# A change to a kernel

A Trainium2 kernel in raw Bass. Each change is traced through the code before it is run; then its result is given, and at the end why.

## The reference

~~~python
import numpy as np
import jax
import jax.numpy as jnp
def _softmax(x, axis=-1):
    return jax.nn.softmax(x, axis=axis)
def _gelu(x):
    return jax.nn.gelu(x, approximate=True)
def _silu(x):
    return jax.nn.silu(x)
def _sigmoid(x):
    return jax.nn.sigmoid(x)
def _layernorm(x, axis=-1, eps=1e-5):
    m = jnp.mean(x, axis=axis, keepdims=True)
    v = jnp.var(x, axis=axis, keepdims=True)
    return (x - m) / jnp.sqrt(v + eps)
def _scatter_add(tgt, idx, src, axis=0):
    return tgt.at[idx].add(src)
def _segment_sum(src, seg, n):
    return jax.ops.segment_sum(src, seg, n)
kernel_name = 'mk_adj_preln_d1_adj_256_5315cd'
def setup_inputs(seed: int = 0):
    np.random.seed(seed)
    _w = jnp.asarray
    def _rec_inputs():
        import jax
        import jax.numpy as jnp
        _gk = jax.random.key(seed)
        x = -0.0005207 + 1.001 * jax.random.normal(jax.random.fold_in(_gk, 1), (8192, 256), jnp.float32)
        _a = jax.random.bernoulli(jax.random.fold_in(_gk, 2), 0.00390625, (8192, 8192))
        adj = _a.astype(jnp.int32)
        return x, adj
    x, adj = _rec_inputs()
    def _L0_gnn_setup():
        import jax, jax.numpy as jnp
        import numpy as np
        N, F_IN, F_OUT = (8192, 256, 256)
        ALPHA = 0.2
        NEG = -9000000000000000.0
        key = jax.random.key(seed)
        k1, k2, k3, k4, k5 = jax.random.split(key, 5)
        h = jax.random.normal(k1, (N, F_IN), dtype=jnp.float32)
        adj = jax.random.randint(k2, (N, N), 0, 2, dtype=jnp.int32)
        W_w = jax.random.normal(k3, (F_IN, F_OUT), dtype=jnp.float32) / np.sqrt(F_IN)
        W_b = jax.random.normal(k4, (F_OUT,), dtype=jnp.float32) * 0.01
        a = jax.random.normal(k5, (2 * F_OUT, 1), dtype=jnp.float32) / np.sqrt(2 * F_OUT)
        return {'h': h, 'adj': adj, 'W_w': W_w, 'W_b': W_b, 'a': a}
    _L0_gnn_all = _L0_gnn_setup()
    _L0_gnn_in = {k: v for k, v in _L0_gnn_all.items() if k in ('W_w', 'W_b', 'a', )}
    del _L0_gnn_all
    return {
        "x": x,
        "adj": adj,
        "L0_gnn_W_w": _L0_gnn_in["W_w"],
        "L0_gnn_W_b": _L0_gnn_in["W_b"],
        "L0_gnn_a": _L0_gnn_in["a"],
    }
def reference(x, adj, L0_gnn_W_w, L0_gnn_W_b, L0_gnn_a):
    import jax
    import jax.numpy as jnp
    def _L0_gnn_ref(h, adj, W_w, W_b, a):
        import jax, jax.numpy as jnp
        import numpy as np
        N, F_IN, F_OUT = (8192, 256, 256)
        ALPHA = 0.2
        NEG = -9000000000000000.0
        Wh = h @ W_w + W_b
        a1 = a[:F_OUT, 0]
        a2 = a[F_OUT:, 0]
        e = jax.nn.leaky_relu((Wh @ a1)[:, None] + (Wh @ a2)[None, :], negative_slope=ALPHA)
        attention = jnp.where(adj > 0, e, NEG)
        attention = jax.nn.softmax(attention, axis=1)
        h_prime = attention @ Wh
        return h_prime
    h = jnp.maximum(_layernorm(x, axis=-1), 0.0)
    x = x + _L0_gnn_ref(h, adj, L0_gnn_W_w, L0_gnn_W_b, L0_gnn_a)
    return x
_drawn_inputs = setup_inputs
def setup_inputs(seed=0):
    import zlib
    import numpy as np
    out = dict(_drawn_inputs(seed))
    spreads = {}
    factors = {'L0_gnn_W_b': 6.633}
    for name, (base, spread) in spreads.items():
        noise = np.random.default_rng([zlib.crc32(name.encode()), seed]).standard_normal(out[name].shape)
        drawn = base * np.exp(spread * noise) if base else spread * noise
        out[name] = jnp.asarray(drawn.astype(out[name].dtype))
    for name, factor in factors.items():
        out[name] = (out[name] * factor).astype(out[name].dtype)
    return out
~~~

## The kernel

This version passes the check below. Lines that stand in the diff are not repeated here, as marked.

~~~python
import concourse.bass as bass
from concourse import mybir
from contextlib import ExitStack
F32 = mybir.dt.float32
# ... lines 5 to 10 stand in the diff
RMAX = bass.bass_isa.ReduceOp.max
RADD = bass.bass_isa.ReduceOp.add
P = 128
QP = 32
NQ = P // QP
SLOPE = 0.2
# ... lines 17 to 51 stand in the diff
            return ctx.enter_context(nc.sbuf_tensor(name, shape, dt))
# ... lines 53 to 83 stand in the diff
        mv = small[:, 96:128].rearrange("p (n v) -> p n v", n=XG)
        rstd = small[:, 128:192]
        shift = small[:, 192:256]
        ones = small[:, 256:384]
        mean_hi = small[:, 384:512].bitcast(F16)
# ... lines 89 to 95 stand in the diff
        acc = ctx.enter_context(nc.psum_tensor("acc", [P, M, 512], F32))
        ps_hT = [acc[:, 0, :], acc[:, 1, :]]
        ps_wh = [acc[:, 2, :], acc[:, 3, :]]
        ps_tot = acc[:, 4, :]
        s_par = sem("params_loaded")
        s_x = [sem(f"x_loaded{k}") for k in range(NB // XG)]
        s_nat = [sem(f"adj_loaded{k}") for k in range(NAT)]
        s_qst = sem("q_stored")
        s_q = sem("q_loaded")
        s_xr = [sem(f"x_rows_loaded{k}") for k in range(2)]
        s_out = [sem(f"out_stored{k}") for k in range(2)]
        s_ident = sem("ident_step")
        s_wsq = sem("w_squares_in_partition")
        s_wsq_all = sem("w_squares_summed")
        s_wnorm = sem("w_norm_ready")
        s_var = sem("variance_ready")
        s_std = sem("std_ready")
        s_norm = sem("norm_factors_ready")
        s_ext = sem("extremes_ready")
# ... lines 115 to 121 stand in the diff
        s_chain = sem("vector_chain")
        s_bn = sem("bn_step")
        s_h = sem("h_ready")
        s_ht = sem("h_transposed")
        s_hT = sem("hT_ready")
# ... lines 127 to 141 stand in the diff
            for k in range(KF):
                sp.dma_start(Wx[:, k, 0:F], W_w[k * P:(k + 1) * P, :]).then_inc(s_par, 16)
# ... lines 144 to 159 stand in the diff
                sp.dma_start(out_rows[s, half], xr[:, half]).then_inc(s_out[half], 16)
# ... lines 161 to 196 stand in the diff
            for half in range(2):
                sp.wait_ge(s_out[half], 16 * NS)
        @block.gpsimd
        def _(pool):
            nc.gpsimd.memset(ident[:, :], 0.0).then_inc(s_ident, 1)
            pool.wait_ge(s_ident, 1)
            nc.gpsimd.affine_select(out=ident[:, :], in_=ident[:, :], compare_op=ALU.not_equal, fill=1.0, base=0,
                                    pattern=[[-1, P]], channel_multiplier=1).then_inc(s_ident, 1)
            pool.wait_ge(s_wsq, 1)
            nc.gpsimd.partition_all_reduce(sc[:, 1:2], sc[:, 0:1], P, RADD).then_inc(s_wsq_all, 1)
            def add_wh(b, k, first):
                pool.wait_ge(s_wh, b + 1)
                if first:
                    nc.gpsimd.tensor_copy(wh_sum[:, k, :], wh[:, b, :]).then_inc(s_sum, 1)
                else:
                    pool.wait_ge(s_sum, b - 1)
                    nc.gpsimd.tensor_tensor(wh_sum[:, k, :], wh_sum[:, k, :], wh[:, b, :], ALU.add).then_inc(s_sum, 1)
            for k in range(2):
                add_wh(k, k, True)
            with pool.Fori(1, NB // 2) as pair:
                for k in range(2):
                    add_wh(2 * pair + k, k, False)
            pool.wait_ge(s_ext, 1)
            nc.gpsimd.partition_all_reduce(top[:, :], ext[:, :], P, RMAX).then_inc(s_top, 1)
        @block.scalar
        def _(act):
            act.wait_ge(s_par, 16 * (KF + 3))
            nc.scalar.activation(h, Wx[:, :, 0:F], ACT.Square, accum_out=sc[:, 0:1]).then_inc(s_wsq, 1)
            act.wait_ge(s_wsq_all, 1)
            nc.scalar.activation(sc[:, 2:3], sc[:, 1:2], ACT.Sqrt, scale=float(F)).then_inc(s_wnorm, 1)
            def std(k):
                act.wait_ge(s_var, k + 1)
                v = rstd[:, k * XG:(k + 1) * XG]
                nc.scalar.activation(v, v, ACT.Sqrt).then_inc(s_std, 1)
            std(0)
            act.wait_ge(s_norm, 1)
            def normalise(b, k, first):
                if not first:
                    act.wait_ge(s_ht, b - 1)
                nc.scalar.activation(h[:, k, :], x_in[:, b, :], ACT.Relu, scale=rstd[:, bass.ds(b, 1)],
                                     bias=shift[:, bass.ds(b, 1)]).then_inc(s_h, 1)
            def copy_hT(b, k, first):
                act.wait_ge(s_ht, b + 1)
                if not first:
                    act.wait_ge(s_whp, b - 1)
                nc.scalar.copy(hT[:, k, :], ps_hT[k][:, 0:F]).then_inc(s_hT, 1)
            normalise(0, 0, True)
            normalise(1, 1, True)
            copy_hT(0, 0, True)
            normalise(2, 0, False)
            copy_hT(1, 1, True)
            def pairs(lo, hi):
                with act.Fori(lo, hi) as pair:
                    for k in range(2):
                        normalise(2 * pair + k + 1, (k + 1) % 2, False)
                        copy_hT(2 * pair + k, k, False)
            at_pair = 1
            for k in range(1, NB // XG):
                turn = k * XG // 2
                pairs(at_pair, turn - 2)
                std(k)
                pairs(turn - 2, turn - 1)
                act.wait_ge(s_norm, k + 1)
                at_pair = turn - 1
            pairs(at_pair, NB // 2 - 1)
# ... lines 262 to 321 stand in the diff
            def step(ins):
                steps[0] += 1
                ins.then_inc(s_chain, 1)
                dve.wait_ge(s_chain, steps[0])
            dve.wait_ge(s_par, 16 * (KF + 3))
            dve.wait_ge(s_wsq, 1)
            for k in range(KF):
                for n in range(2):
                    step(nc.vector.tensor_tensor_reduce(out=prod, in0=Wx[:, k, 0:F], in1=a_row[:, n, :],
                                                        scale=1.0, scalar=0.0, op0=ALU.mult, op1=ALU.add,
                                                        accum_out=Wx[:, k, F + n:F + n + 1]))
            for n in range(2):
                step(nc.vector.tensor_tensor_reduce(out=prod, in0=bias[:, 0:F], in1=a_row[:, n, :],
                                                    scale=1.0, scalar=0.0, op0=ALU.mult, op1=ALU.add,
                                                    accum_out=bias[:, F + n:F + n + 1]))
            step(nc.vector.memset(ones, 1.0))
            step(nc.vector.memset(tiny[:, :], TINY))
            step(nc.vector.memset(mean[:, :], 0.0))
            step(nc.vector.tensor_reduce(sc[:, 3:4], bias[:, 0:F], AX.X, ALU.max, apply_absolute_value=True))
            def stats(b, n):
                nc.vector.bn_stats(st[:, n, :], x_in[:, b, :]).then_inc(s_bn, 1)
            def norm(k):
                cols = slice(k * XG, (k + 1) * XG)
                dve.wait_ge(s_bn, (k + 1) * XG)
                for n in range(XG):
                    ins = nc.vector.bn_aggr(mv[:, n, :], st[:, n, :])
                step(ins)
                nc.vector.tensor_scalar(rstd[:, cols], mv[:, :, 1], EPS, None, ALU.add).then_inc(s_var, 1)
                dve.wait_ge(s_std, k + 1)
                step(nc.vector.reciprocal(rstd[:, cols], rstd[:, cols]))
                ins = nc.vector.scalar_tensor_tensor(out=shift[:, cols], in0=mv[:, :, 0], scalar=-1.0, in1=rstd[:, cols],
                                                     op0=ALU.mult, op1=ALU.mult)
                ins.then_inc(s_norm, 1)
                dve.wait_ge(s_norm, k + 1)
            def add_bias(b, k):
                dve.wait_ge(s_whp, b + 1)
                nc.vector.tensor_tensor(wh_s_t[:, b, :], ps_wh[k][:, 0:F2], bias[:, :], ALU.add).then_inc(s_wh, 1)
            dve.wait_ge(s_x[0], 16 * NQ)
            for n in range(XG):
                stats(n, n)
            norm(0)
            for k in range(NB // XG):
                first, half, last = k * XG // 2, (2 * k + 1) * XG // 4, (k + 1) * XG // 2
                more = k + 1 < NB // XG
                if more:
                    dve.wait_ge(s_x[k + 1], 16 * NQ)
                for pair in range(first, half):
                    for n in range(2):
                        add_bias(2 * pair + n, n)
                    if more:
                        for n in range(4 * (pair - first), 4 * (pair - first) + 4):
                            stats((k + 1) * XG + n, n)
                if more:
                    norm(k + 1)
                with dve.Fori(half, last) as pair:
# ... lines 377 to 395 stand in the diff
            step(nc.vector.tensor_scalar(z_j[:, :], z_j[:, :], top[:, 1:2], None, ALU.subtract))
            step(nc.vector.tensor_scalar(t_j[:, :], t_j[:, :], top[:, 1:2], None, ALU.add))
            nc.vector.tensor_scalar(sc[:, 5:6], top[:, 0:1], top[:, 1:2], None, ALU.add).then_inc(s_zt, 1)
            step(nc.vector.memset(s_in, 1.0))
# ... lines 400 to 417 stand in the diff
            nc.vector.tensor_copy(mean[0:1, 0:F], mean_hi[0:1, :])
            nc.vector.tensor_copy(mean[0:1, F:F1], sc[0:1, 8:9])
# ... lines 420 to 438 stand in the diff
                dve.wait_ge(s_xr[half], 16 * s + 16)
                nc.vector.reciprocal(rden[:, lo:lo + H], acc[:, lo:lo + H, F]).then_inc(s_rden, 1)
                dve.wait_ge(s_rden, 2 * s + (half + 1))
# ... lines 442 to 467 stand in the diff
        def _(pe):
            pe.wait_ge(s_ident, 2)
            def transpose_h(b, k, first):
                pe.wait_ge(s_h, b + 1)
                if not first:
                    pe.wait_ge(s_hT, b - 1)
                for c in range(KF):
                    ins = nc.tensor.transpose(ps_hT[k][:, c * P:(c + 1) * P], h[:, k, c * P:(c + 1) * P], ident)
                ins.then_inc(s_ht, 1)
            def project(b, k, first):
                pe.wait_ge(s_hT, b + 1)
                if not first:
                    pe.wait_ge(s_wh, b - 1)
                for c in range(KF):
                    ins = nc.tensor.matmul(ps_wh[k][:, 0:F2], hT[:, k, c * P:(c + 1) * P], Wx[:, c, :],
                                           start=(c == 0), stop=(c == KF - 1))
                ins.then_inc(s_whp, 1)
            transpose_h(0, 0, True)
            transpose_h(1, 1, True)
            project(0, 0, True)
            transpose_h(2, 0, False)
            project(1, 1, True)
            with pe.Fori(1, NB // 2 - 1) as pair:
                for k in range(2):
                    transpose_h(2 * pair + k + 1, (k + 1) % 2, False)
                    project(2 * pair + k, k, False)
            transpose_h(NB - 1, 1, False)
            project(NB - 2, 0, False)
            project(NB - 1, 1, False)
            pe.wait_ge(s_sum, NB)
            for k in range(2):
# ... lines 499 to 539 stand in the diff
_INS = ["x", "adj", "L0_gnn_W_w", "L0_gnn_W_b", "L0_gnn_a"]
def kernel(**inputs):
    import numpy as np
    import concourse.bacc as bacc
    from concourse.bass_utils import run_bass_kernel_spmd
    nc = bacc.Bacc("TRN2", target_bir_lowering=False, num_devices=1)
    arrays, args = {}, []
    for name in _INS:
        arr = np.ascontiguousarray(inputs[name])
        arrays[f"in_{name}"] = arr
        args.append(nc.dram_tensor(f"in_{name}", arr.shape, mybir.dt.from_np(arr.dtype), kind="ExternalInput").ap())
    out = nc.dram_tensor("out", arrays["in_x"].shape, F32, kind="ExternalOutput").ap()
    gat_layer(nc, *args, out)
    r = run_bass_kernel_spmd(nc, [arrays], core_ids=[0])
    return r.results[0]["out"]
~~~

## The check

Each version is built for the chip and then run in the instruction-level simulator with its race detector on. The run must end, and the outputs must be finite and agree with the reference within bounds. A version can fail by a data race, a semaphore race, a deadlock, NaN or inf, wrong values, a read of memory that it has not written, or a refusal by the build. The simulator fills memory that was never written with NaN and refuses most reads of bytes that still belong to an earlier tile.

## Change 1, to the kernel above

~~~diff
--- before.py
+++ after.py
@@ -5,6 +5,7 @@
 F16 = mybir.dt.float16
 BF16 = mybir.dt.bfloat16
 I32 = mybir.dt.int32
+F8 = mybir.dt.float8e5
 ALU = mybir.AluOpType
 ACT = mybir.ActivationFunctionType
 AX = mybir.AxisListType
@@ -17,35 +18,38 @@
 EPS = 1e-5
 EXPONENT = 0x7F800000
 HEADROOM = 2.0 ** 11
-BIG = 2.0 ** 96
+TOP_WEIGHT = 2.0 ** 12
+EDGE = 2.0 ** 14
 TINY = 2.0 ** -100
 def gat_layer(nc, x, adj, W_w, W_b, a, out):
     N, F = x.shape
     F1 = F + 1
     F2 = F + 2
-    JQ = N // NQ
-    NW = JQ // (2 * QP)
-    NB = 2 * NW
+    NB = N // P
     R = 1024
     NS = N // R
     M = R // P
     H = M // 2
-    CW = 4
-    RING = 2 * CW
-    NC = NW // CW
-    SETS = 4
+    NC = 4
+    Y = NB // NC
+    CW = Y // 4
+    NI = Y // 2
+    NK = NB // 2
+    SETS = 8
     SQ = R // QP // SETS
     NSET = NC * SETS
     NAT = 4
+    R8 = 6
+    RING = 4
     KF = F // P
-    XG = 16
+    XG = Y
     AHEAD = 2
-    x_cols = x.rearrange("(a w c e) f -> a c w (e f)", a=NQ, c=QP, e=2)
+    x_cols = x.rearrange("(a k w c e) f -> a k c w (e f)", a=NQ, k=NC, w=CW, c=QP)
     x_rows = x.rearrange("(s h m p) f -> s h p m f", h=2, m=H, p=P)
     out_rows = out.rearrange("(s h m p) f -> s h p m f", h=2, m=H, p=P)
     adj_v = adj.rearrange("(s n q r) (a k j) -> s n k a r q j", n=SETS, q=SQ, r=QP, a=NQ, k=NC)
     q_dram = nc.dram_tensor("q_rows", [NS, R], F32)
-    q_store = q_dram.ap().rearrange("s (p f) -> (s p) f", f=NB)
+    q_store = q_dram.ap().rearrange("s r -> (s r)").rearrange("(a z c e) -> a c z e", a=NQ, z=NC * CW, c=QP)
     ctx = ExitStack()
     with ctx:
         def sb(name, shape, dt):
@@ -53,31 +57,36 @@
         def sem(name):
             return ctx.enter_context(nc.semaphore(name))
         X = sb("X", [P, NB + AHEAD, F2], F32)
+        X16 = X[:, :, :].bitcast(F16).rearrange("p b (k f) -> p b k f", k=2)
         wh_s_t = X[:, AHEAD:AHEAD + NB, :]
         wh = X[:, AHEAD:AHEAD + NB, 0:F]
         wh_one = X[:, AHEAD:AHEAD + NB, 0:F1]
         s_in = X[:, AHEAD:AHEAD + NB, F]
         t_in = X[:, AHEAD:AHEAD + NB, F1]
-        nat = sb("adj_rows", [P, NAT, SQ, CW * 2 * QP], I32)
-        rows16 = sb("adj_rows16", [P, 2, SQ, CW * 2 * QP], BF16)
-        cols16 = sb("adj_cols16", [P, CW, R, 2], BF16)
-        q_bc = sb("q_bc", [P, 2, R], F32)
+        nat = sb("adj_rows", [P, NAT, SQ, 4 * QP * CW], I32)
+        rows8 = sb("adj_rows8", [P, R8, SQ, 4 * QP * CW], F8)
+        cols8 = sb("adj_cols8", [P, CW, R, 4], F8)
         xr = sb("xr", [P, 2, H, F], F32)
         tiny = sb("tiny", [P, P], BF16)
         mean = sb("mean_wh", [P, F2], F16)
         r_j = sb("r_j", [P, NB], F32)
         c_j = sb("c_j", [P, NB], F32)
+        sigma = sb("sigma", [P, 1], F32)
         rden = sb("rden", [P, M], F32)
-        work = sb("work", [P, RING * 2 * R], F32)
-        Wt = work[:, :].rearrange("p (w e i) -> p w e i", w=RING, e=2)
+        EB = 2 * RING - 1
+        work = sb("work", [P, 2 * RING * R + EB * R + R], F32)
+        Wt = work[:, 0:2 * RING * R].rearrange("p (u e i) -> p u e i", u=RING, e=2)
+        Et = work[:, 2 * RING * R:(2 * RING + EB) * R].bitcast(F16).rearrange("p (b k i) -> p b k i", b=EB, k=2)
+        q_odd = sb("q_odd", [P, R], F32)
+        q_bc = [work[:, (2 * RING + EB) * R:], q_odd[:, :]]
         x_in = work[:, :].rearrange("p (b f) -> p b f", b=NB)
         h = xr[:, 0, 0:2, :]
         hT = xr[:, 0, 2:4, :]
         prod = h[:, 0, :]
         a_row = hT
-        Wx = q_bc[:, 1, 0:KF * F2].rearrange("p (k f) -> p k f", k=KF)
-        bias = q_bc[:, 1, KF * F2:(KF + 1) * F2]
-        ident = q_bc[:, 1, (KF + 1) * F2:(KF + 1) * F2 + P]
+        Wx = q_odd[:, 0:KF * F2].rearrange("p (k f) -> p k f", k=KF)
+        bias = q_odd[:, KF * F2:(KF + 1) * F2]
+        ident = q_odd[:, (KF + 1) * F2:(KF + 1) * F2 + P]
         wh_sum = xr[:, 1, 0:2, :]
         small = xr[:, 1, 2:4, :].rearrange("p k f -> p (k f)")
         st = small[:, 0:96].rearrange("p (n v) -> p n v", n=XG)
@@ -89,7 +98,6 @@
         t_j = sb("t_j", [P, NB], F32)
         z_j = sb("z_j", [P, NB], F32)
         q_j = sb("q_j", [P, NB], F32)
-        q_rows = sb("q_rows_sb", [P, NB], F32)
         ext = sb("ext", [P, 2], F32)
         top = sb("top", [P, 2], F32)
         sc = sb("sc", [P, 16], F32)
@@ -115,7 +123,7 @@
         s_top = sem("extremes_of_all_ready")
         s_zt = sem("exponents_ready")
         s_exp = sem("exps_ready")
-        s_qn = sem("q_in_rows")
+        s_qn = sem("q_ready")
         s_c = sem("column_factors_ready")
         s_tot = sem("sum_wh_in_psum")
         s_mean = sem("mean_wh_ready")
@@ -127,15 +135,26 @@
         s_whp = sem("wh_in_psum")
         s_wh = sem("wh_ready")
         s_sum = sem("wh_summed")
+        s_xhi = sem("x_hi_ready")
         s_X = sem("X_ready")
         s_cast = sem("adj_cast")
         s_T = sem("adj_transposed")
         s_W = sem("products_ready")
         s_M = sem("weights_ready")
-        s_pe = sem("word_block_multiplied")
+        s_H = sem("weights_hi_ready")
+        s_E = sem("weights_split")
+        s_pe = sem("units_multiplied")
+        s_pn = sem("f32_block_multiplied")
         s_fin = sem("acc_complete")
         s_rden = sem("rden_ready")
         s_ev = sem("acc_read")
+        LAST = RING - 1
+        def whole(b):
+            return b % (2 * RING) == 2 * RING - 1
+        def splits(b):
+            return b + 1 - (b + 1) // (2 * RING)
+        NPE = NK - 3
+        NPN = NK // RING - 1
         block = ctx.enter_context(nc.Block())
         @block.sync
         def _(sp):
@@ -144,16 +163,15 @@
             sp.dma_start(bias[:, 0:F], W_b.rearrange("(o f) -> o f", o=1).broadcast_to([P, F])).then_inc(s_par, 16)
             for k in range(2):
                 sp.dma_start(a_row[:, k, :], a[k * F:(k + 1) * F, :].rearrange("f o -> o f").broadcast_to([P, F])).then_inc(s_par, 16)
-            for k in range(NB // XG):
-                w = slice(k * XG // 2, (k + 1) * XG // 2)
-                xw = x_in[:, k * XG:(k + 1) * XG, :].rearrange("p (w e) f -> p w (e f)", e=2)
+            for k in range(NC):
+                xk = x_in[:, k * Y:(k + 1) * Y, :].rearrange("p (w e) f -> p w (e f)", e=4)
                 for q in range(NQ):
-                    sp.dma_start(xw[QP * q:QP * (q + 1)], x_cols[q, :, w, :]).then_inc(s_x[k], 16)
+                    sp.dma_start(xk[QP * q:QP * (q + 1)], x_cols[q, k]).then_inc(s_x[k], 16)
             def load_adj(s, n):
                 for q in range(NQ):
                     sp.dma_start(nat[QP * q:QP * (q + 1), n % NAT], adj_v[s, n % SETS, n // SETS, q]).then_inc(s_nat[n % NAT], 16)
-            def load_q(s, half):
-                sp.dma_start(q_bc[:, half], q_dram.ap()[bass.ds(s, 1), :].broadcast_to([P, R])).then_inc(s_q, 16)
+            def load_q(s):
+                sp.dma_start(q_bc[s % 2], q_dram.ap()[s:s + 1, :].broadcast_to([P, R])).then_inc(s_q, 16)
             def load_xr(s, half):
                 sp.dma_start(xr[:, half], x_rows[s, half]).then_inc(s_xr[half], 16)
             def store(s, half):
@@ -161,36 +179,30 @@
             for n in range(NAT):
                 load_adj(0, n)
             sp.wait_ge(s_qn, 1)
-            sp.dma_start(q_store, q_rows[:, :]).then_inc(s_qst, 16)
-            sp.wait_ge(s_qst, 16)
-            load_q(0, 0)
-            for n in range(NAT, NSET):
-                sp.wait_ge(s_cast, n - NAT + 1)
-                load_adj(0, n)
-                if n == 12:
-                    sp.wait_ge(s_mean, 1)
-                    load_q(1, 1)
-                    for half in range(2):
-                        load_xr(0, half)
-            def super_row(s, odd, last):
+            for q in range(NQ):
+                sp.dma_start(q_store[q], q_j[QP * q:QP * (q + 1), :].rearrange("p (z e) -> p z e", e=4)).then_inc(s_qst, 16)
+            sp.wait_ge(s_qst, 16 * NQ)
+            load_q(0)
+            for s in range(NS):
                 for n in range(NSET):
-                    sp.wait_ge(s_cast, NSET * s + (n - NAT + 1))
+                    if s == 0 and n < NAT:
+                        continue
+                    sp.wait_ge(s_cast, NSET * s + n - NAT + 1)
                     load_adj(s, n)
-                    if n == 8 and not last:
-                        sp.wait_ge(s_W, NW * s)
-                        load_q(s + 1, 1 - odd)
-                    if n == 12:
+                    if n == 8 and s + 1 < NS:
+                        if s == 0:
+                            sp.wait_ge(s_mean, 1)
+                        sp.wait_ge(s_W, NK * s + 1)
+                        load_q(s + 1)
+                    if n == 12 and s:
                         for half in range(2):
                             sp.wait_ge(s_ev, M * s - H * (1 - half))
                             store(s - 1, half)
                     if n == 20:
                         for half in range(2):
-                            sp.wait_ge(s_out[half], 16 * s)
+                            if s:
+                                sp.wait_ge(s_out[half], 16 * s)
                             load_xr(s, half)
-            with sp.Fori(0, NS // 2 - 1) as two:
-                super_row(2 * two + 1, 1, False)
-                super_row(2 * two + 2, 0, False)
-            super_row(NS - 1, 1, True)
             for half in range(2):
                 sp.wait_ge(s_ev, M * NS - H * (1 - half))
                 store(NS - 1, half)
@@ -262,60 +274,93 @@
             normalise(NB - 1, 1, False)
             copy_hT(NB - 2, 0, False)
             copy_hT(NB - 1, 1, False)
-            def cast(s, c, m, first=False):
-                n = SETS * c + m
-                act.wait_ge(s_nat[m], 16 * NQ * NC * s + 16 * NQ * (c + 1))
-                if not first:
-                    act.wait_ge(s_T, NSET * s + (n - 1))
-                nc.scalar.activation(rows16[:, m % 2], nat[:, m], ACT.Relu, scale=BIG).then_inc(s_cast, 1)
-            def product(s, odd, c, i, first=False):
-                k = CW * c + i
+            def cast(g, m):
+                n = SETS * g + m
+                act.wait_ge(s_nat[n % NAT], 16 * NQ * (n // NAT + 1))
+                if n >= R8:
+                    act.wait_ge(s_T, n - R8 + 1)
+                nc.scalar.activation(rows8[:, n % R8], nat[:, n % NAT], ACT.Relu, scale=EDGE, saturate=False).then_inc(s_cast, 1)
+            def product(g, i):
+                s, k = g // NC, NI * (g % NC) + i
                 if k == 0:
                     act.wait_ge(s_q, 16 * s + 16)
-                if not first:
-                    if k == RING - 1:
-                        act.wait_ge(s_fin, M * s)
+                before = NK * s + k - RING
+                if before >= 0:
+                    act.wait_ge(s_E, before + 1)
+                    if i % RING == LAST:
+                        if before % NK == NK - 1:
+                            act.wait_ge(s_fin, M * s)
+                        else:
+                            act.wait_ge(s_pn, NPN * s + k // RING)
+                for e in range(2):
+                    ins = nc.scalar.mul(Wt[:, i % RING, e, :], q_bc[s % 2], r_j[:, 2 * k + e:2 * k + e + 1])
+                ins.then_inc(s_W, 1)
+            def high(g, i):
+                s, k = g // NC, NI * (g % NC) + i
+                act.wait_ge(s_M, NK * s + k + 1)
+                before = NK * s + k - RING
+                if before >= 0:
+                    row, u = before // NK, before % NK
+                    if u >= NK - 2:
+                        act.wait_ge(s_fin, M * row + M)
                     else:
-                        act.wait_ge(s_pe, (NW - 1) * s + (k - RING + 1 + (1 if k < RING else 0)))
-                for e in range(2):
-                    ins = nc.scalar.mul(Wt[:, k % RING, e, :], q_bc[:, odd, :], r_j[:, 2 * k + e:2 * k + e + 1])
-                ins.then_inc(s_W, 1)
-            def chunk(s, odd, c, first=False, last=False):
-                end = last and c == NC - 1
-                nx = (s, odd, c + 1) if c + 1 < NC else (s + 1, 1 - odd, 0)
-                n2 = (s, c + 2) if c + 2 < NC else (s + 1, c + 2 - NC)
-                early = first and c == 0
-                if not end:
-                    product(*nx, 0, early)
-                    product(*nx, 1, early)
-                    cast(nx[0], nx[2], 1)
-                    cast(nx[0], nx[2], 2)
-                    product(*nx, 2, early)
-                    product(*nx, 3, early)
-                    cast(nx[0], nx[2], 3)
-                if not (last and c + 2 >= NC):
-                    cast(*n2, 0)
-            for m in range(2):
-                cast(0, 0, m, True)
+                        act.wait_ge(s_pe, NPE * row + max(u, 1))
+                at, n = 2 * (i % RING), 1 if i % RING == LAST else 2
+                nc.scalar.copy(Et[:, at:at + n, 0, :], Wt[:, i % RING, 0:n, :]).then_inc(s_H, 1)
+            def x_high(k):
+                for b in (2 * k, 2 * k + 1):
+                    if not whole(b):
+                        if b >= AHEAD:
+                            act.wait_ge(s_X, b - AHEAD + 1)
+                        nc.scalar.mul(X16[:, b, 0, 0:F1], wh_one[:, b, :], c_j[:, b:b + 1]).then_inc(s_xhi, 1)
+            for m in range(4):
+                cast(0, m)
             act.wait_ge(s_zt, 1)
             nc.scalar.activation(q_j[:, :], z_j[:, :], ACT.Exp, scale=1.0 - SLOPE)
             nc.scalar.activation(r_j[:, :], t_j[:, :], ACT.Exp, scale=1.0 - SLOPE)
             nc.scalar.activation(c_j[:, :], t_j[:, :], ACT.Exp, scale=SLOPE)
-            nc.scalar.activation(sc[:, 6:7], sc[:, 5:6], ACT.Exp, scale=SLOPE).then_inc(s_exp, 1)
-            for m in range(2, SETS):
-                cast(0, 0, m)
-            cast(0, 1, 0)
+            nc.scalar.activation(sc[:, 6:7], sc[:, 5:6], ACT.Exp, scale=SLOPE)
+            nc.scalar.activation(sc[:, 9:10], sc[:, 5:6], ACT.Exp, scale=1.0 - SLOPE).then_inc(s_exp, 1)
+            for m in range(4, SETS):
+                cast(0, m)
             act.wait_ge(s_exp, 1)
-            for i in range(CW):
-                product(0, 0, 0, i, True)
-            for c in range(NC):
-                chunk(0, 0, c, first=True)
-            with act.Fori(0, NS // 2 - 1) as two:
-                for odd in (1, 0):
-                    for c in range(NC):
-                        chunk(2 * two + (2 - odd), odd, c)
-            for c in range(NC):
-                chunk(NS - 1, 1, c, last=True)
+            act.wait_ge(s_c, 1)
+            act.wait_ge(s_sum, NB)
+            for i in range(3):
+                product(0, i)
+            cast(1, 0)
+            def unit_high(g, i):
+                if g < NC:
+                    x_high(NI * g + i)
+                high(g, i)
+            def ahead(make, g, i):
+                if g < NC * NS:
+                    make(g, i)
+            for g in range(NC * NS):
+                unit_high(g, 0)
+                unit_high(g, 1)
+                ahead(cast, g + 1, 1)
+                ahead(cast, g + 1, 2)
+                product(g, 3)
+                unit_high(g, 2)
+                product(g, 4)
+                unit_high(g, 3)
+                ahead(cast, g + 1, 3)
+                product(g, 5)
+                product(g, 6)
+                ahead(cast, g + 1, 4)
+                unit_high(g, 4)
+                unit_high(g, 5)
+                ahead(cast, g + 1, 5)
+                product(g, 7)
+                ahead(product, g + 1, 0)
+                unit_high(g, 6)
+                unit_high(g, 7)
+                ahead(cast, g + 1, 6)
+                ahead(cast, g + 1, 7)
+                ahead(product, g + 1, 1)
+                ahead(product, g + 1, 2)
+                ahead(cast, g + 2, 0)
         @block.vector
         def _(dve):
             steps = [0]
@@ -377,19 +422,20 @@
                     for n in range(2):
                         add_bias(2 * pair + n, n)
             dve.wait_ge(s_wh, NB)
-            def transpose(s, c, m, first=False):
-                dve.wait_ge(s_cast, NSET * s + (SETS * c + m + 1))
-                if not first:
-                    dve.wait_ge(s_M, NW * s + CW * c)
-                rows = cols16[:, :, m * SQ * QP:(m + 1) * SQ * QP, :].rearrange("p w i e -> p w (i e)").bitcast(I32)
+            def transpose(g, m):
+                n = SETS * g + m
+                dve.wait_ge(s_cast, n + 1)
+                if g:
+                    dve.wait_ge(s_M, NI * g)
+                rows = cols8[:, :, m * SQ * QP:(m + 1) * SQ * QP, :].rearrange("p w i e -> p w (i e)").bitcast(I32)
                 nc.vector.transpose(rows.rearrange("p w (q r) -> p q w r", q=SQ),
-                                    rows16[:, m % 2].bitcast(I32).rearrange("p q (w c) -> p q w c", w=CW)).then_inc(s_T, 1)
+                                    rows8[:, n % R8].bitcast(I32).rearrange("p q (w c) -> p q w c", w=CW)).then_inc(s_T, 1)
             step(nc.vector.tensor_copy(t_j[:, :], t_in))
             nc.vector.tensor_reduce(ext[:, 0:1], t_j[:, :], AX.X, ALU.max)
             step(nc.vector.tensor_reduce(sc[:, 4:5], t_j[:, :], AX.X, ALU.min))
             nc.vector.tensor_scalar(ext[:, 1:2], sc[:, 4:5], -1.0, None, ALU.mult).then_inc(s_ext, 1)
-            for m in range(2):
-                transpose(0, 0, m, True)
+            for m in range(4):
+                transpose(0, m)
             dve.wait_ge(s_top, 1)
             step(nc.vector.tensor_scalar(sc[:, 10:11], top[:, 0:1], -1.0, None, ALU.mult))
             step(nc.vector.tensor_scalar(z_j[:, :], s_in, sc[:, 10:11], top[:, 1:2], ALU.max, ALU.min))
@@ -400,18 +446,17 @@
             dve.wait_ge(s_wnorm, 1)
             step(nc.vector.tensor_scalar(sc[:, 3:4], sc[:, 3:4], sc[:, 2:3], 1.0, ALU.add, ALU.max))
             dve.wait_ge(s_exp, 1)
-            by_w = q_j[:, :].rearrange("p (w e) -> p e w", e=2)
-            by_c = q_rows[:, :].rearrange("p (c e) -> p e c", e=2)
-            nc.vector.transpose(by_c[:, 0], by_w[:, 0])
-            nc.vector.transpose(by_c[:, 1], by_w[:, 1]).then_inc(s_qn, 1)
+            def inverse_power(o, v, top_value):
+                step(nc.vector.tensor_scalar(o.bitcast(I32), v.bitcast(I32), EXPONENT, EXPONENT, ALU.bitwise_and, ALU.bitwise_xor))
+                step(nc.vector.tensor_scalar(o, o, top_value, None, ALU.mult))
+            inverse_power(sigma[:, :], sc[:, 9:10], TOP_WEIGHT)
+            nc.vector.tensor_scalar(q_j[:, :], q_j[:, :], sigma[:, :], None, ALU.mult).then_inc(s_qn, 1)
             step(nc.vector.tensor_scalar(sc[:, 7:8], sc[:, 6:7], sc[:, 3:4], None, ALU.mult))
-            step(nc.vector.tensor_scalar(sc[:, 8:9].bitcast(I32), sc[:, 7:8].bitcast(I32), EXPONENT, EXPONENT,
-                                         ALU.bitwise_and, ALU.bitwise_xor))
-            step(nc.vector.tensor_scalar(sc[:, 8:9], sc[:, 8:9], HEADROOM, None, ALU.mult))
+            inverse_power(sc[:, 8:9], sc[:, 7:8], HEADROOM)
             nc.vector.tensor_scalar(c_j[:, :], c_j[:, :], sc[:, 8:9], 2.0, ALU.mult, ALU.mult).then_inc(s_c, 1)
             dve.wait_ge(s_c, 1)
-            for m in range(2, SETS):
-                transpose(0, 0, m, True)
+            for m in range(4, SETS):
+                transpose(0, m)
             dve.wait_ge(s_tot, 1)
             step(nc.vector.tensor_scalar(sc[:, 11:12], sc[:, 8:9], 1.0 / N, None, ALU.mult))
             step(nc.vector.tensor_scalar(mean_hi, ps_tot[:, 0:F], sc[:, 11:12], None, ALU.mult))
@@ -420,19 +465,27 @@
             nc.vector.scalar_tensor_tensor(out=mean[QP:QP + 1, 0:F], in0=ps_tot[QP:QP + 1, 0:F], scalar=sc[QP:QP + 1, 11:12],
                                            in1=mean_hi[QP:QP + 1, :], op0=ALU.mult, op1=ALU.subtract).then_inc(s_mean, 1)
             dve.wait_ge(s_sum, NB)
-            def weights(s, c, i):
-                k = CW * c + i
-                dve.wait_ge(s_W, NW * s + (k + 1))
-                dve.wait_ge(s_T, NSET * s + SETS * (c + 1))
-                edges = cols16[:, i].rearrange("p i e -> p e i")
-                slot = Wt[:, k % RING]
-                nc.vector.scalar_tensor_tensor(out=slot, in0=slot, scalar=1.0, in1=edges,
+            def weights(g, i):
+                dve.wait_ge(s_W, NI * g + i + 1)
+                dve.wait_ge(s_T, SETS * (g + 1))
+                edges = cols8[:, i // 2, :, 2 * (i % 2):2 * (i % 2) + 2].rearrange("p i e -> p e i")
+                slot = Wt[:, i % RING]
+                nc.vector.scalar_tensor_tensor(out=slot, in0=slot, scalar=sigma[:, 0:1], in1=edges,
                                                op0=ALU.max, op1=ALU.min).then_inc(s_M, 1)
-            def x_scaled(k):
+            def low(g, i):
+                dve.wait_ge(s_H, NI * g + i + 1)
+                at, n = 2 * (i % RING), 1 if i % RING == LAST else 2
+                nc.vector.tensor_tensor(Et[:, at:at + n, 1, :], Wt[:, i % RING, 0:n, :], Et[:, at:at + n, 0, :],
+                                        ALU.subtract).then_inc(s_E, 1)
+            def x_low(k):
                 for b in (2 * k, 2 * k + 1):
-                    if b >= AHEAD:
+                    if whole(b):
                         dve.wait_ge(s_X, b - AHEAD + 1)
-                    nc.vector.tensor_scalar(X[:, b, 0:F1], wh_one[:, b, :], c_j[:, b:b + 1], None, ALU.mult).then_inc(s_X, 1)
+                        nc.vector.tensor_scalar(X[:, b, 0:F1], wh_one[:, b, :], c_j[:, b:b + 1], None, ALU.mult).then_inc(s_X, 1)
+                    else:
+                        dve.wait_ge(s_xhi, splits(b))
+                        nc.vector.scalar_tensor_tensor(out=X16[:, b, 1, 0:F1], in0=wh_one[:, b, :], scalar=c_j[:, b:b + 1],
+                                                       in1=X16[:, b, 0, 0:F1], op0=ALU.mult, op1=ALU.subtract).then_inc(s_X, 1)
             def finish(s, half):
                 lo = H * half
                 dve.wait_ge(s_fin, M * s + (lo + H))
@@ -442,26 +495,39 @@
                 for m in range(lo, lo + H):
                     nc.vector.scalar_tensor_tensor(out=xr[:, half, m - lo, :], in0=acc[:, m, 0:F], scalar=rden[:, m:m + 1],
                                                    in1=xr[:, half, m - lo, :], op0=ALU.mult, op1=ALU.add).then_inc(s_ev, 1)
-            def chunk(s, c, first=False, last=False):
-                end = last and c == NC - 1
-                nx = (s, c + 1) if c + 1 < NC else (s + 1, 0)
-                for i in range(CW):
-                    if first:
-                        x_scaled(CW * c + i)
-                    if i == 2 and c == 1 and not first:
-                        for half in range(2):
-                            finish(s - 1, half)
-                    weights(s, c, i)
-                for m in range(SETS):
-                    if not end:
-                        transpose(*nx, m)
-            for c in range(NC):
-                chunk(0, c, first=True)
-            with dve.Fori(1, NS - 1) as s:
-                for c in range(NC):
-                    chunk(s, c)
-            for c in range(NC):
-                chunk(NS - 1, c, last=True)
+            def unit_low(g, i):
+                if g < NC:
+                    x_low(NI * g + i)
+                low(g, i)
+            def turn(g, lo, hi):
+                if g + 1 < NC * NS:
+                    for m in range(lo, hi):
+                        transpose(g + 1, m)
+            def finish_last(g, half):
+                if g and g % NC == 0:
+                    finish(g // NC - 1, half)
+            for g in range(NC * NS):
+                weights(g, 0)
+                weights(g, 1)
+                unit_low(g, 0)
+                unit_low(g, 1)
+                finish_last(g, 0)
+                weights(g, 2)
+                weights(g, 3)
+                finish_last(g, 1)
+                unit_low(g, 2)
+                weights(g, 4)
+                unit_low(g, 3)
+                weights(g, 5)
+                weights(g, 6)
+                unit_low(g, 4)
+                unit_low(g, 5)
+                weights(g, 7)
+                turn(g, 0, 4)
+                unit_low(g, 6)
+                turn(g, 4, 6)
+                unit_low(g, 7)
+                turn(g, 6, 8)
             for half in range(2):
                 finish(NS - 1, half)
         @block.tensor
@@ -499,41 +565,58 @@
                 ins = nc.tensor.matmul(ps_tot[:, 0:F], ones, wh_sum[:, k, :], start=(k == 0), stop=(k == 1))
             ins.then_inc(s_tot, 1)
             pe.wait_ge(s_mean, 1)
-            def part(m, k, e, last=False):
-                return nc.tensor.matmul(acc[:, m, 0:F1], Wt[:, k % RING, e, m * P:(m + 1) * P], X[:, 2 * k + e, 0:F1],
-                                        start=False, stop=last)
-            def first_blocks(s, first):
-                pe.wait_ge(s_M, NW * s + 1)
+            def part(m, k, e, n, last=False):
+                return nc.tensor.matmul(acc[:, m, 0:F1], Et[:, 2 * (k % RING) + e, 1 if n == 2 else 0, m * P:(m + 1) * P],
+                                        X16[:, 2 * k + e, 1 if n == 1 else 0, 0:F1], start=False, stop=last)
+            def in_f32(m, k):
+                return nc.tensor.matmul(acc[:, m, 0:F1], Wt[:, LAST, 1, m * P:(m + 1) * P], X[:, 2 * k + 1, 0:F1],
+                                        start=False, stop=False)
+            def first_units(s, first):
+                pe.wait_ge(s_E, NK * s + 2)
                 if first:
-                    pe.wait_ge(s_X, 2)
+                    pe.wait_ge(s_X, 4)
                 for m in range(M):
                     if not first:
                         pe.wait_ge(s_ev, M * s + (m + 1 - M))
                     nc.tensor.matmul(acc[:, m, 0:F1], tiny[:, :], mean[:, 0:F1], start=True, stop=False)
-                    for e in range(2):
-                        ins = part(m, 0, e)
+                    for k in range(2):
+                        for e in range(2):
+                            for n in range(3):
+                                ins = part(m, k, e, n)
                 ins.then_inc(s_pe, 1)
-            def blocks(s, k, first):
-                pe.wait_ge(s_M, NW * s + (k + 1))
+            def unit(s, k, first):
+                if k % RING == LAST:
+                    pe.wait_ge(s_M, NK * s + (k + 1))
+                    if first:
+                        pe.wait_ge(s_X, 2 * k + 2)
+                    for m in range(M):
+                        ins = in_f32(m, k)
+                    ins.then_inc(s_pn, 1)
+                pe.wait_ge(s_E, NK * s + (k + 1))
                 if first:
                     pe.wait_ge(s_X, 2 * k + 2)
-                for e in range(2):
+                for e in range(1 if k % RING == LAST else 2):
                     for m in range(M):
-                        ins = part(m, k, e)
+                        for n in range(3):
+                            ins = part(m, k, e, n)
                 ins.then_inc(s_pe, 1)
-            def last_blocks(s, first):
-                pe.wait_ge(s_M, NW * s + NW)
+            def last_units(s, first):
+                pe.wait_ge(s_E, NK * s + NK)
                 if first:
                     pe.wait_ge(s_X, NB)
                 for m in range(M):
                     for e in range(2):
-                        ins = part(m, NW - 1, e, e == 1)
+                        for n in range(3):
+                            part(m, NK - 2, e, n)
+                    in_f32(m, NK - 1)
+                    for n in range(3):
+                        ins = part(m, NK - 1, 0, n, n == 2)
                     ins.then_inc(s_fin, 1)
             def super_row(s, first):
-                first_blocks(s, first)
-                for k in range(1, NW - 1):
-                    blocks(s, k, first)
-                last_blocks(s, first)
+                first_units(s, first)
+                for k in range(2, NK - 2):
+                    unit(s, k, first)
+                last_units(s, first)
             super_row(0, True)
             with pe.Fori(1, NS) as s:
                 super_row(s, False)
~~~

### Trace

1. The diff, hunk by hunk.
   - Constants: fp8e5 `F8`, `TOP_WEIGHT`, `EDGE`. N=8192 gives NB=64, NC=4, Y=16, CW=4, NI=8, NK=32, NS=8, M=8, SETS=8, SQ=4, NSET=32, R8=6, RING=4. New views `x_cols` and `q_store`.
   - Buffers: `rows8`, `cols8`, `sigma`, `q_odd`, `X16`; `work` is cut into `Wt`, `Et` and `q_bc[0]`; `q_rows` is gone.
   - Semaphores `s_xhi`, `s_H`, `s_E`, `s_pn`; helpers `whole` and `splits`.
   - SP: x loads, q store in four DMAs, one unrolled row loop.
   - ACT: fp8 cast, product, high halves of weights and X.
   - DVE: fp8 transposes, sigma, low halves, new interleave.
   - PE: three fp16 products per block, one fp32 block per four units.

2. Space. In bytes per partition: nat 32768, rows8 12288, cols8 16384, X 66·258·4=68112, q_odd 4096, work 16·1024·4=65536, xr 8192, all small tensors about 2200. The total is near 209550, against about 208 KiB. The old one was rows 8192 + q_bc 8192 + q_rows 256; the new one is 12288 + 4096 + 4, so 252 bytes less. It fits.

3. Layout. `x_cols` puts node a·2048+k·512+w·128+4c+e at partition 32a+c, block 16k+4w+e. `adj_v` puts column 128w+4c+e inside a 512-wide row. Four fp8 make one int32 word at (w,c); the 32×32 transpose gives `cols8[32a+c, w, 128m+32q+r, e]`. `weights` reads `[i // 2, :, 2*(i%2):+2]`, which are blocks 16g+2i and +1. `q_store` with z=4k+w has index a·2048+128z+4c+e. All three agree.

4. Do the numbers stay in range? `inverse_power` gives 2^13/2^floor(log2 v), v=exp(0.8·sc5), the largest q·r. Weights stay below 2^14, so `min` with EDGE=2^14 never cuts one, and 2^14 is exact in e5m2 and below fp16's limit. `q_j` times sigma and `max` with sigma scale every weight alike, and the division by column F removes it. X is bounded near 2^13 by HEADROOM. Hi·hi, hi·lo and lo·hi leave an error near 2^-22. A zero edge gives zero in both halves.

5. Aliases in `work`. `q_bc[0]` covers x_in blocks 60 to 63. `load_q(0)` follows `s_qst`, `s_qn`, `s_exp`, and DVE's `s_wh` NB, so all x reads are over. `Et` spans 7·2048 fp16 = 14336, exactly 7·1024 words; LAST uses slot 6 only. `q_odd` holds Wx, bias and ident; `load_q(1)` waits `s_mean`, behind PE's last use. `load_xr(0)` at n=20 is behind the same wait.

6. Can X16 overwrite unread wh? Block b is written on slot b, which held wh of b-2. ACT waits `s_X` ≥ b-1; DVE raised that after reading wh b-2, and for a split block only after `s_xhi`. b=8: `splits(8)`=9-1=8, and the non-whole blocks through 8 number eight. b=7 is whole: DVE waits `s_X` ≥ 6, and block 5 had its high half waited on. b=9: `s_X` ≥ 8 covers the whole block 7. Pool's reads are covered by `s_sum` NB on both engines. The ones in `s_in` and the scaled c_j reach ACT through `s_c`. Closed.

7. Ring reuse. `high` on unit k waits for PE on k-4: NPE=29 increments per row (one for units 0 and 1, then k=2..29), so unit u is count max(u,1). At row s, k=0, u=28 asks 28; k=1 asks 29; k=2 and 3 ask `s_fin` 8s. `product` waits `s_E` of k-4; for LAST also `s_pn` ≥ 7s+k//4: k=7 asks 1, unit 3's count; k=31 asks 7, unit 27's; k=3 asks `s_fin` 8s. DVE's low read of Wt and ACT's high read both precede `s_E`. Et rewritten by `high` follows PE, which followed `s_E`.

8. PE operands. k%4==3 has `in_f32` on `Wt[LAST,1]` and block 2k+1, which is 7 mod 8, the whole block; e=0 uses Et 6 and a split block. The waits are `s_M` k+1 and `s_X` 2k+2. `last_units` has `s_E` NK(s+1), which implies `s_M`. `first_units` opens each bank with start=True; afterwards one accumulation group per bank. As the Trainium skill's PSUM page states, a start clears a whole bank's bits for the quadrants written, and each m has its own bank.

9. Does the interleave deadlock? For g=0: products 0..2, H0, H1 (needs L0: w0, w1, L0 ready). The casts (1,1) and (1,2) are n=9 and 10, needing `s_T` ≥ 4 and 5; eight exist. P3, H2, P4 (`s_E` ≥ 1), H3, P5, P6 (`s_E` ≥ 3, L2 ready after H2). H4 needs `s_pe` 1; P7 needs L3 and `s_pn` 1, both available. P'0 needs L4, which DVE runs after w6. H6 follows L5; H7 needs w7 and `s_X` 14 from L6. L6 is behind transposes (1,0..3), whose casts precede it. Cast (1,6) n=14 needs `s_T` ≥ 9, given by transpose (1,0); cast (2,0) n=16 needs 11, given by (1,2). Transposes 6 and 7 come after L7. No cycle.

10. Row edge, g=4s. `finish(s-1,·)` waits `s_fin`, which needs only `s_E` 32s; the xr load was at n=20 of the row before. SP blocked at n=12 has loaded through (4s+1,4), and ACT needs at most casts (4s+1,1) and (4s+1,2) before DVE reaches both finishes, which follow L1 and w3. H4 needs `first_units`, which needs `s_ev` of all banks, already on DVE's queue ahead of L2. At n=8, SP asks `s_W` ≥ 32s+1; that product is placed before the later casts, and its q was loaded a row earlier. At the last g, `ahead` and `turn` stop at 32.

11. SP counters. The nat slot of n waits `s_cast` n-3, and the cast waits 64·(n//4+1), so one group is in flight per semaphore. `s_q` has one load in flight, since `s_W` NK·s+1 follows the wait for 16s+16. This respects the warning in the Trainium skill's DMA page about two DMAs sharing one count. `s_qst` waits for all 64.

12. DVE and ACT on themselves. `low` reads Wt written by `weights`, through `s_M` then `s_H`. `weights` reads cols8 after `s_T` 8(g+1). `transpose` waits `s_M` 8g before overwriting them. rows8 slot n%6 waits `s_T` n-5. sigma comes from stepped ops. Closed.

13. Legality. A PE pair is always fp16 with fp16 or fp32 with fp32, apart from the unchanged tiny and mean. `saturate=False` on `activation` is a keyword the Trainium skill does not say anything about; no printed line contradicts it.

14. Weighing. No fault was met. The riskiest new access is ACT's write of `X16[:, b, 0]` over wh b-2, closed by `act.wait_ge(s_X, b - AHEAD + 1)`. The remaining doubt lies in the builder's view of the fp8 cast. The forecast is a pass.

Verdict before the run: it passes the check (chance of passing: 83 in 100).

### Result

The version passed the check. It also gave the right result on a Trainium2 chip.

## Why change 1 passed

A near version failed with a semaphore race:

~~~text
SemaphoreRace: SP (I-122) increments semaphore 110:q_loaded from 16 to 32 and is not ordered after Activation (I-1843)'s wait for it >= 16, which can be met by SP (I-95) (incremented it to 16) and also by this update: on hardware the wait may pass after either.
~~~

From that version to this one:

~~~diff
--- before.py
+++ after.py
@@ -169,6 +169,6 @@
                     sp.dma_start(xk[QP * q:QP * (q + 1)], x_cols[q, k]).then_inc(s_x[k], 16)
             def load_adj(s, n):
-                for q in range(SQ):
-                    sp.dma_start(nat[:, n % NAT, q], adj_v[s, n % SETS, n // SETS, :, :, q]).then_inc(s_nat[n % NAT], 16)
+                for q in range(NQ):
+                    sp.dma_start(nat[QP * q:QP * (q + 1), n % NAT], adj_v[s, n % SETS, n // SETS, q]).then_inc(s_nat[n % NAT], 16)
             def load_q(s):
                 sp.dma_start(q_bc[s % 2], q_dram.ap()[s:s + 1, :].broadcast_to([P, R])).then_inc(s_q, 16)
@@ -193,6 +193,5 @@
                         if s == 0:
                             sp.wait_ge(s_mean, 1)
-                        else:
-                            sp.wait_ge(s_W, NK * s)
+                        sp.wait_ge(s_W, NK * s + 1)
                         load_q(s + 1)
                     if n == 12 and s:
@@ -278,5 +277,5 @@
             def cast(g, m):
                 n = SETS * g + m
-                act.wait_ge(s_nat[n % NAT], 16 * SQ * (n // NAT + 1))
+                act.wait_ge(s_nat[n % NAT], 16 * NQ * (n // NAT + 1))
                 if n >= R8:
                     act.wait_ge(s_T, n - R8 + 1)
~~~

The easiest break is `s_q`: every row's q load raises the same semaphore, and ACT waits for `16 * s + 16` only in `product` at k = 0. Load s+1 must not be issued before that wait has passed, unless it is ordered after load s's own increments.

The line that holds this is `sp.wait_ge(s_W, NK * s + 1)`. The increment that makes `s_W` 32s+1 belongs to the row's first product, which ACT issues after its `s_q` wait.

The near version waited only for `s_mean` at s = 0. That leads back to DVE, Pool, PE and earlier ACT work and to no product. Its other SP wait at n = 8, `s_cast` ≥ 5, is met by casts issued before any product. So `load_q(1)` could raise 16 to 32 with ACT's wait for 16 still open, which is what the message reports. For later rows `NK * s` also stopped one product short; no run shows that case.

The kernel before the change loaded q for row 1 at n = 12, after `s_cast` ≥ 9, and ACT issued cast 8 after the first products. In later rows `s_cast` ≥ 32s+5 did the same. The change moves row 0's load up to n = 8, whose `s_cast` ≥ 5 is met before any product, and with eight casts per chunk cast 32s+4 now comes before the row's first product, so that cover is gone in both places.

The rule comes from the message. The Trainium skill's DMA page agrees: increments of two DMAs in flight on one semaphore can meet a wait before the first has landed.

The trace in hindsight. The forecast was right. Step 11 decided it: "`s_W` NK·s+1 follows the wait for 16s+16" names the exact order that the near version lacked.

Step 9 is false in "`s_X` 14 from L6": `x_high(7)` splits block 14 and waits 14-2+1 = 13, given by block 12 in `x_low(6)`; block 15 is whole. Step 4 is false in "X is bounded near 2^13": the factor is 2^(13-f) on values below 2^(f+1), so the bound is 2^14.

Step 13 left the builder's view of `saturate=False` open; the passing build settles that it is accepted, and the chip run gave right values with it.

To carry over. When a kernel reorders or regroups the work between loads that share one semaphore and that the consumer waits for one by one, not only for their total, check that each later load waits on something the consumer does after its own wait for the earlier load, or on the earlier load's own completion, in the first row as well as the steady ones. A count that covered this indirectly, such as a cast count, must be recounted against the new issue order.
